# A change to a kernel

A Trainium2 kernel in raw Bass. Each change is traced through the code before it is run; then its result is given, and at the end why.

## The inputs

From the reference program:

~~~python
kernel_name = 'mk_gnn_preln_d4_gnn_r8_4be431'
~~~

The reference program's inputs, by name, type and shape:

~~~text
x: float32 [6250, 128]
src: int32 [106250]
dst: int32 [106250]
edge_attr_128: float32 [106250, 128]
L0_gnn_W1: float32 [128, 128]
L0_gnn_b1: float32 [128]
L0_gnn_W2: float32 [128, 128]
L0_gnn_b2: float32 [128]
L0_gnn_eps: float32 []
L1_gnn_W1: float32 [128, 128]
L1_gnn_b1: float32 [128]
L1_gnn_W2: float32 [128, 128]
L1_gnn_b2: float32 [128]
L1_gnn_gamma: float32 [128]
L1_gnn_beta: float32 [128]
L2_gnn_weight_l: float32 [128, 128]
L2_gnn_weight_r: float32 [128, 128]
L2_gnn_att: float32 [1, 4, 32]
L2_gnn_bias: float32 [128]
L3_gnn_W_gcn: float32 [128, 128]
L3_gnn_b_gcn: float32 [128]
L3_gnn_W_ln: float32 [128, 128]
~~~

## The kernel

This version passes the check below. Parts that the changes do not touch are left out, as marked.

~~~python
from contextlib import ExitStack
import concourse.bass as bass
from concourse import mybir
f32 = mybir.dt.float32
i32 = mybir.dt.int32
ALU = mybir.AluOpType
ACT = mybir.ActivationFunctionType
AX = mybir.AxisListType
P = 128
BIG = 1e30
LN_EPS = 1e-5
BN_EPS = 1e-5
SLOPE = 0.2
HEADS = 4
HF = P // HEADS
GT = 4
RING = 4
CB = 4
class Chain:
    def __init__(self, eng, sem):
        self.eng, self.sem, self.base, self.n = eng, sem, 0, 0
    def at(self, step, per):
        self.n, self.left = step * per + self.base, per
    def done(self, steps, per):
        self.base += steps * per
        self.n = self.base
    def link(self, ins):
        ins.then_inc(self.sem, 1)
        self.n = self.n + 1
        self.eng.wait_ge(self.sem, self.n)
    def one(self, ins):
        self.base += 1
        self.n = self.base
        ins.then_inc(self.sem, 1)
        self.eng.wait_ge(self.sem, self.n)
def build(nc, x, src, dst, edge_attr, g0_w1, g0_b1, g0_w2, g0_b2, g0_eps, g1_w1, g1_b1, g1_w2, g1_b2,
          g1_gamma, g1_beta, g2_wl, g2_wr, g2_att, g2_bias, g3_w, g3_b, g3_wln, out):
    N = x.shape[0]
    E = src.shape[0]
    ITERS = -(-E // (P * GT * RING))
    GROUPS = ITERS * RING
    T = GROUPS * GT
    NB = -(-N // P)
    CHUNKS = -(-(NB + 1) // CB)
    NBP = CHUNKS * CB
    NW = NBP * P
    CHAINS = 32
    SEG = T // CHAINS
    SL = SEG * P
    assert SEG * CHAINS == T and HEADS * CHAINS == P and N + P <= NW and CHUNKS % 2 == 1
    FULL = E // P
    TG = -(-T // P)
    REST = N - (NB - 1) * P
    ctx = ExitStack()
    with ctx:
        def sb(name, shape, dt=f32):
            return ctx.enter_context(nc.sbuf_tensor(name, shape, dt))
        def sem(name):
            return ctx.enter_context(nc.semaphore(name))
        def dram(name, shape, dt=f32):
            return nc.dram_tensor(name, shape, dt, kind="Internal").ap()
# ... lines 62 to 65 left out
        X = sb("X", [P, NBP, P])
        H = sb("H", [P, NBP, P])
        HT = sb("HT", [P, NW + 4])
        AD = sb("AD", [P, 2, NW + 4])
        ACC, DEG = AD[:, 0, :], AD[:, 1, :]
        SRC = sb("SRC", [P, T])
        LD = sb("LD", [P, T])
        WIN = sb("WIN", [1, T], i32)
        EA = sb("EA", [P, RING * GT, P])
        G = sb("G", [P, RING * GT, P])
        MSG = sb("MSG", [P, 2 * GT, P])
        OH = sb("OH", [P, 2 * GT, P])
        OHT = sb("OHT", [P, 2 * GT, P])
        EL = sb("EL", [P, T, HEADS])
        IDX = sb("IDX", [P, RING * GT], i32)
        ident = sb("ident", [P, P])
        iota_row = sb("iota_row", [P, P])
        ones = sb("ones", [P, P])
        W = {n: sb("w_" + n, [P, P]) for n in ("g0_1", "g0_2", "g1_1", "g1_2", "g3", "ln_raw", "ln")}
        WLR = sb("w_lr", [P, 2 * P])
# ... lines 86 to 88 left out
        ST = sb("ST", [P, max(2 * CB, CHUNKS), 6])
        MV = sb("MV", [P, 2 * CB, 2])
        MEAN, VAR, SD, RS, NM = (sb(n, [P, NBP]) for n in ("MEAN", "VAR", "SD", "RS", "NM"))
# ... lines 92 to 96 left out
        PS = ctx.enter_context(nc.psum_tensor("PS", [P, 8, GT * P], f32))
        S, F = HT[:, 0:SL], HT[:, SL:2 * SL]
        NEW = ACC[:, 0:SL + 1]
        KEEP = ACC[:, SL + 1:2 * SL + 2]
# ... lines 101 to 130 left out
        s_ea = [sem(f"edge_rows_loaded_{q}") for q in range(RING)]
# ... lines 132 to 134 left out
        s_msg = sem("messages_ready")
        s_relu = sem("messages_rectified")
        s_oh = sem("onehots_ready")
        s_mm = sem("group_products_done")
        s_add = sem("tile_added")
# ... lines 140 to 169 left out
        s_alc = sem("weights_copied")
        s_az = sem("accumulator_cleared")
        s_out = sem("output_written")
        CREDIT = 4
        mm = lambda g: g + (CREDIT + 1)
# ... lines 175 to 177 left out
        def settle(eng):
            eng.sem_inc(s_settle, 1)
        def window_starts(which, i):
            return nc.values_load_multi_w_load_instructions(
                WIN[0:1, bass.ds(i * (RING * GT), RING * GT)], engines=[which], min_val=0, max_val=N,
                skip_runtime_bounds_check_because="a window starts at a destination, or at N in the padding")[1]
        def chunks(eng, body):
            with eng.Fori(0, CHUNKS // 2) as j:
                body(2 * j, 0)
                body(2 * j + 1, 1)
            body(CHUNKS - 1, 0)
        def nodes(buf, c):
            return buf[:, bass.ds(c * CB, CB), :]
        def wide(buf, c):
            return buf[:, bass.ds(c * (CB * P), CB * P)]
        A0, A1, AB, A3 = range(4)
        G0, G1, GA, G3 = range(4)
        block = ctx.enter_context(nc.Block())
        @block.sync
        def _(sp):
            def edges(view, ap, at):
                full = FULL // P
                last = FULL - full * P
                sp.dma_start(view[:, 0:full, :], ap[0:full * P * P].rearrange("(g p f) -> p g f", p=P, f=P)).then_inc(s_raw, 16)
                sp.dma_start(view[0:last, full, :], ap[full * P * P:FULL * P].rearrange("(p f) -> p f", f=P)).then_inc(s_raw, 16)
                sp.dma_start(view[last:last + 1, full, 0:E - FULL * P], ap[FULL * P:E].unsqueeze(0)).then_inc(s_raw, 16)
            sp.wait_ge(s_pre, 1)
            edges(dst_raw, dst, 0)
# ... lines 206 to 212 left out
            for c, ap in ((B01, g0_b1), (B02, g1_b2), (B11, g1_b1), (B3, g3_b), (GAM, g1_gamma), (BET, g1_beta)):
                sp.dma_start(cols[:, c:c + 1], ap.unsqueeze(1)).then_inc(s_w, 16)
            sp.dma_start(cols[:, ATT:ATT + 1], g2_att.rearrange("a h f -> (h f) a")).then_inc(s_w, 16)
            sp.dma_start(cols[:, E1:E1 + 1], g0_eps.unsqueeze(0).to_broadcast([P, 1])).then_inc(s_w, 16)
            for c, ap in ((0, g0_b2), (1, g2_bias)):
                sp.dma_start(rows[:, c, :], ap.unsqueeze(0)).then_inc(s_w, 16)
            sp.wait_ge(s_raw, 16 * 6)
            body = dst_line[1:T * P + 1]
            whole = T // P
            sp.dma_start(body[0:whole * P * P].rearrange("(g p f) -> p g f", p=P, f=P), dst_raw[:, 0:whole, :]).then_inc(s_line, 16)
            sp.dma_start(body[whole * P * P:T * P].rearrange("(p f) -> p f", f=P), dst_raw[0:T - whole * P, whole, :]).then_inc(s_line, 16)
            sp.dma_start(dst_line[0:1].unsqueeze(0), ends[:, 0:1]).then_inc(s_line, 16)
            sp.dma_start(dst_line[T * P + 1:T * P + 2].unsqueeze(0), ends[:, 1:2]).then_inc(s_line, 16)
            def store_table(n, count):
                view = table[n].rearrange("(b p) f -> p b f", p=P)
                def one(c, _):
                    sp.wait_ge(s_h, c + (CHUNKS * count + 1))
                    sp.dma_start(view[:, bass.ds(c * CB, CB), :], nodes(H, c)).then_inc(s_tab, 16)
                chunks(sp, one)
            store_table(0, 0)
            ea_view = edge_attr[0:FULL * P, :].rearrange("(t p) f -> p t f", p=P)
            def load_ea(i, q, tiles=GT):
                sp.wait_ge(s_msg, i * RING + (q + 1))
                sp.dma_start(EA[:, q * GT:q * GT + tiles, :], ea_view[:, bass.ds(i * (RING * GT) + q * GT, tiles), :]).then_inc(s_ea[q], 16)
            with sp.Fori(0, ITERS - 1) as i:
                for q in range(RING):
                    load_ea(i, q)
            for q in range(RING):
                here = min(GT, FULL - ((ITERS - 1) * RING + q) * GT)
                assert here > 0
                load_ea(ITERS - 1, q, here)
            tail_slot = FULL - (ITERS - 1) * RING * GT
            sp.dma_start(EA[0:E - FULL * P, tail_slot, :], edge_attr[FULL * P:E, :]).then_inc(s_ea[tail_slot // GT], 16)
            store_table(1, 1)
            hl_view = hl_table.rearrange("(b p) f -> p b f", p=P)
            hr_view = table[2].rearrange("(b p) f -> p b f", p=P)
            def store_lr(c, par):
                sp.wait_ge(s_lrc, c + 1)
                sp.dma_start(hl_view[:, bass.ds(c * CB, CB), :], EA[:, par * CB:(par + 1) * CB, :]).then_inc(s_lrt[par], 16)
                sp.dma_start(hr_view[:, bass.ds(c * CB, CB), :], G[:, par * CB:(par + 1) * CB, :]).then_inc(s_lrt[par], 16)
            chunks(sp, store_lr)
            for par in range(2):
                sp.wait_ge(s_lrt[par], lr_stored(par))
            def load_windows(starts, q):
                for k in range(GT):
                    sp.dma_start(EA[:, q * GT + k, :], hl_table[bass.ds(starts[q * GT + k], P), :]).then_inc(s_ea[q], 16)
            def keep_xj(i, q):
                sp.wait_ge(s_gath[q], i * (16 * GT) + 16 * GT * (GA * ITERS + 1))
                sp.dma_start(xj_store[bass.ds(i * RING + q, 1), :, :].rearrange("a p f -> p (a f)"),
                             G[:, q * GT:(q + 1) * GT, :].rearrange("p k f -> p (k f)")).then_inc(s_xj[q], 16)
# ... lines 263 to 273 left out
            sp.wait_ge(s_line, 16 * 4)
            sp.wait_ge(s_zz, GROUPS)
            for off, where in ((1, NEW), (0, KEEP)):
                line = bass.AP(dst_line.tensor, off, [[SL, CHAINS], [1, SL + 1]])
                for h in range(HEADS):
                    sp.dma_start(where[h * CHAINS:(h + 1) * CHAINS, :].bitcast(i32), line).then_inc(s_seg, 16)
            def load_xj(i, q):
                sp.wait_ge(s_msg, i * RING + (GROUPS + q + 1))
                sp.dma_start(EA[:, q * GT:(q + 1) * GT, :].rearrange("p k f -> p (k f)"),
                             xj_store[bass.ds(i * RING + q, 1), :, :].rearrange("a p f -> p (a f)")).then_inc(s_ea[q], 16)
            for q in range(RING):
                sp.wait_ge(s_xj[q], 16 * ITERS)
# ... lines 286 to 289 left out
            def store_g3(c, par):
                sp.wait_ge(s_lrc, c + (CHUNKS + 1))
                sp.dma_start(g3_view[:, bass.ds(c * CB, CB), :], G[:, par * CB:(par + 1) * CB, :]).then_inc(s_lrt[par], 16)
            chunks(sp, store_g3)
            sp.wait_ge(s_x1, CHUNKS)
# ... lines 295 to 298 left out
        def _(pool):
            nc.gpsimd.memset(dst_raw, N)
            nc.gpsimd.memset(src_raw, 0)
            nc.gpsimd.memset(ends[:, 0:1], -1)
            nc.gpsimd.memset(ends[:, 1:2], N + 1)
            nc.gpsimd.memset(X[:, NB - 1:NBP, :], 0.0)
            nc.gpsimd.memset(ones[:], 1.0)
            nc.gpsimd.memset(consts[:, 0:1], LN_EPS)
            nc.gpsimd.memset(consts[:, 1:2], 1.0)
            nc.gpsimd.memset(att4[:], 0.0)
            nc.gpsimd.iota(iota_row[:], [[1, P]], base=0, channel_multiplier=0, allow_small_or_imprecise_dtypes=True)
            nc.gpsimd.memset(AD[:], 0.0)
            nc.gpsimd.memset(HT[:], 0.0)
            nc.gpsimd.memset(ident[:], 0.0).then_inc(s_pre, 1)
            pool.wait_ge(s_pre, 1)
            nc.gpsimd.affine_select(out=ident[:], in_=ident[:], compare_op=ALU.not_equal, fill=1.0, base=0,
                                    pattern=[[-1, P]], channel_multiplier=1).then_inc(s_pre, 1)
            def gather(n, before, ready):
                for s, value in ready:
                    pool.wait_ge(s, value)
                with pool.Fori(0, ITERS) as i:
                    for q in range(RING):
                        before(i, q)
                        pool.wait_ge(s_idx, i * RING + (n * GROUPS + q + 1))
                        settle(pool)
                        for k in range(GT):
                            slot = q * GT + k
                            nc.gpsimd.indirect_dma_start(
                                G[:, slot, :], None, table[n],
                                bass.IndirectOffsetOnAxis(IDX[:, slot:slot + 1], 0)).then_inc(s_gath[q], 16)
            gather(G0, lambda i, q: pool.wait_ge(s_msg, i * RING + (q + 1)), [(s_tab, 16 * CHUNKS)])
            gather(G1, lambda i, q: pool.wait_ge(s_mm, mm(i * RING + (q - RING + A1 * GROUPS))), [(s_tab, 32 * CHUNKS)])
            def attention_slot(i, q):
                pool.wait_ge(s_xj[q], i * 16)
                pool.wait_ge(s_el, i * RING + (q + 1))
            gather(GA, attention_slot, [(s_lrt[par], lr_stored(par)) for par in range(2)])
            gather(G3, lambda i, q: pool.wait_ge(s_mm, mm(i * RING + (q - RING + A3 * GROUPS))), [(s_lrt[par], g3_stored(par)) for par in range(2)])
        @block.scalar
        def _(act):
            chain = Chain(act, s_achain)
            act.sem_inc(s_el, CREDIT)
            def indices(n, i, q):
                act.wait_ge(s_gath[q], i * (16 * GT) + 16 * GT * n * ITERS)
                nc.scalar.copy(IDX[:, q * GT:(q + 1) * GT], SRC[:, bass.ds(i * (RING * GT) + q * GT, GT)]).then_inc(s_idx, 1)
            def turns(n, body):
                for q in range(RING):
                    indices(n, 0, q)
                with act.Fori(0, ITERS - 1) as i:
                    for q in range(RING):
                        body(i, q)
                        indices(n, i + 1, q)
                for q in range(RING):
                    body(ITERS - 1, q)
            def norm_rows(n):
                act.wait_ge(s_var, (n + 1) * CHUNKS)
                nc.scalar.activation(SD[:], VAR[:], ACT.Sqrt, bias=consts[:, 0:1]).then_inc(s_sd, 1)
                act.wait_ge(s_ln, n + 1)
                if n:
                    act.wait_ge(s_tab, 16 * CHUNKS * min(n, 2))
                def one(c, _):
                    for k in range(CB):
                        last = nc.scalar.activation(
                            H[:, bass.ds(c * CB + k, 1), :].rearrange("p a f -> p (a f)"),
                            X[:, bass.ds(c * CB + k, 1), :].rearrange("p a f -> p (a f)"),
                            ACT.Relu, bias=NM[:, bass.ds(c * CB + k, 1)], scale=RS[:, bass.ds(c * CB + k, 1)])
                    last.then_inc(s_h, 1)
                chunks(act, one)
            def copy_ht(n):
                def one(c, par):
                    act.wait_ge(s_tp, c + (n * CHUNKS + 1))
                    nc.scalar.copy(wide(HT, c), PS[:, par, :]).then_inc(s_ht, 1)
                chunks(act, one)
            def hidden_chunk(n, bias, c, par):
                act.wait_ge(s_m1, c + (n * CHUNKS + 1))
                nc.scalar.activation(MSG[:, par * GT:(par + 1) * GT, :].rearrange("p k f -> p (k f)"), PS[:, 4 + par, :],
                                     ACT.Relu, bias=cols[:, bias:bias + 1]).then_inc(s_z, 1)
# ... lines 375 to 377 left out
            def rectify(i, q):
                act.wait_ge(s_msg, i * RING + (CREDIT + q + 1))
                m = MSG[:, (q % 2) * GT:(q % 2 + 1) * GT, :]
                nc.scalar.activation(m, m, ACT.Relu).then_inc(s_relu, 1)
# ... lines 382 to 386 left out
            def output1(c, par):
                hidden_chunk(1, B11, c, par)
                act.wait_ge(s_yp, c + 1)
                nc.scalar.activation(wide(ACC, c), PS[:, 6 + par, :], ACT.Identity, bias=cols[:, B02:B02 + 1]).then_inc(s_y, 1)
            chunks(act, output1)
            act.wait_ge(s_bva, 1)
# ... lines 393 to 395 left out
            def batch_norm(c, _):
                nc.scalar.activation(wide(ACC, c), wide(ACC, c), ACT.Identity, bias=small[:, 3:4], scale=small[:, 2:3]).then_inc(s_bn, 1)
            chunks(act, batch_norm)
            norm_rows(2)
            copy_ht(2)
            def stage_lr(c, par):
                act.wait_ge(s_lrp, c + 1)
                nc.scalar.copy(EA[:, par * CB:(par + 1) * CB, :].rearrange("p (b s) f -> p b s f", s=2),
                               PS[:, 4 + 2 * par:6 + 2 * par, :].rearrange("p b (s w f) -> p b w s f", s=2, w=2)[:, :, 0])
                nc.scalar.copy(G[:, par * CB:(par + 1) * CB, :].rearrange("p (b s) f -> p b s f", s=2),
                               PS[:, 4 + 2 * par:6 + 2 * par, :].rearrange("p b (s w f) -> p b w s f", s=2, w=2)[:, :, 1]).then_inc(s_lrc, 1)
# ... lines 407 to 414 left out
            def copy_oht(i, q):
                b = q % 2
                act.wait_ge(s_ohtp, i * RING + (q + 1))
                nc.scalar.copy(OHT[:, b * GT:(b + 1) * GT, :].rearrange("p k f -> p (k f)"), PS[:, b, :]).then_inc(s_oht, 1)
            def copy_logits(i, q):
                b = q % 2
                act.wait_ge(s_lg, i * RING + (q + 1))
                nc.scalar.copy(EL[:, bass.ds(i * (RING * GT) + q * GT, GT), :],
                               PS[:, 4 + b, 0:GT * HEADS].rearrange("p (k h) -> p k h", h=HEADS)).then_inc(s_el, 1)
            def attend(i, q):
                if q < RING - 1:
                    copy_oht(i, q + 1)
                elif not isinstance(i, int):
                    copy_oht(i + 1, 0)
                b = q % 2
                act.wait_ge(s_zz, i * RING + (q + 1))
                nc.scalar.mul(MSG[:, b * GT:(b + 1) * GT, :].rearrange("p k f -> p (k f)"), PS[:, 2 + b, :], SLOPE).then_inc(s_sl, 1)
                copy_logits(i, q)
            copy_oht(0, 0)
            turns(GA, attend)
            for n, g in enumerate(range(0, SEG, GT)):
                w = min(GT, SEG - g)
                act.wait_ge(s_sc, n + 1)
                nc.scalar.copy(S[:, g * P:(g + w) * P], PS[:, n % 2, 0:w * P]).then_inc(s_scc, 1)
            act.wait_ge(s_sub, 1)
            nc.scalar.activation(S, S, ACT.Exp).then_inc(s_exp, 1)
            norm_rows(3)
            def stage_g3(c, par):
                nc.scalar.copy(G[:, par * CB:(par + 1) * CB, :].rearrange("p k f -> p (k f)"), PS[:, 4 + par, :]).then_inc(s_lrc, 1)
                nc.scalar.copy(wide(ACC, c), PS[:, 6 + par, :]).then_inc(s_ht, 1)
            for c in (0, 1):
                act.wait_ge(s_lrp, CHUNKS + c + 1)
                stage_g3(c, c)
            with act.Fori(1, CHUNKS // 2) as j:
                for par in range(2):
                    act.wait_ge(s_lrt[par], j * 16 + lr_stored(par))
# ... lines 451 to 456 left out
            def hidden3(c, par):
                act.wait_ge(s_dv, c + 1)
                nc.scalar.activation(MSG[:, par * GT:(par + 1) * GT, :], MSG[:, par * GT:(par + 1) * GT, :],
                                     ACT.Relu, bias=cols[:, B3:B3 + 1]).then_inc(s_z, 1)
            chunks(act, hidden3)
        @block.vector
        def _(dve):
# ... lines 464 to 468 left out
            chain.one(nc.vector.tensor_copy(dst_f, dst_raw))
            nc.vector.tensor_tensor(loc_f, dst_f, dst_f[:, :, 0:1].to_broadcast([P, TG, P]), ALU.subtract).then_inc(s_f, 1)
            dve.wait_ge(s_tp0, 1)
            nc.vector.tensor_copy(SRC[:], PS[:, 0:2, :].rearrange("p b f -> p (b f)")[:, 0:T])
# ... lines 473 to 483 left out
            NORM_LINKS = 2
            def norm_stats(c, par):
                settle(dve)
                for k in range(CB):
                    last = nc.vector.bn_stats(ST[:, par * CB + k, :], X[:, bass.ds(c * CB + k, 1), :].rearrange("p a f -> p (a f)"))
                chain.link(last)
                settle(dve)
                for k in range(CB):
                    last = nc.vector.bn_aggr(MV[:, par * CB + k, :], ST[:, par * CB + k, :])
                chain.link(last)
                nc.vector.tensor_copy(MEAN[:, bass.ds(c * CB, CB)], MV[:, par * CB:(par + 1) * CB, 0])
                return nc.vector.tensor_copy(VAR[:, bass.ds(c * CB, CB)], MV[:, par * CB:(par + 1) * CB, 1])
            def norm_scales(n):
                dve.wait_ge(s_sd, n + 1)
                chain.one(nc.vector.reciprocal(RS[:], SD[:]))
                nc.vector.scalar_tensor_tensor(NM[:], MEAN[:], -1.0, RS[:], ALU.mult, ALU.mult).then_inc(s_ln, 1)
            dve.wait_ge(s_x, 32)
            def first_norm(c, par):
                chain.at(c, NORM_LINKS)
                norm_stats(c, par).then_inc(s_var, 1)
# ... lines 504 to 506 left out
            def start0(c, par):
                dve.wait_ge(s_tp, c + 1)
                nc.vector.tensor_scalar(wide(ACC, c), PS[:, par, :], cols[:, E1:E1 + 1], None, ALU.mult).then_inc(s_acc0, 1)
            chunks(dve, start0)
            iota_b = iota_row[:].unsqueeze(1).to_broadcast([P, GT, P])
            def onehot(i, q, a):
                b = q % 2
                where = LD[:, bass.ds(i * (RING * GT) + q * GT, GT)].unsqueeze(2).to_broadcast([P, GT, P])
                nc.vector.tensor_tensor(OH[:, b * GT:(b + 1) * GT, :], iota_b, where, ALU.is_equal).then_inc(s_oh, 1)
            def add(i, q, a, starts, degrees=False):
                b = q % 2
                first = i * (RING * GT) + q * GT
                dve.wait_ge(s_mm, mm(i * RING + (q + a * GROUPS)))
                for k in range(GT):
                    dve.wait_ge(s_add, first + (a * T + GT * CREDIT + k))
                    if degrees:
                        w = AD[:, :, bass.ds(starts[q * GT + k], P)]
                        nc.vector.tensor_tensor(w, w, PS[:, 2 * b:2 * b + 2, k * P:(k + 1) * P], ALU.add).then_inc(s_add, 1)
                    else:
                        w = ACC[:, bass.ds(starts[q * GT + k], P)]
                        nc.vector.tensor_tensor(w, w, PS[:, 2 * b, k * P:(k + 1) * P], ALU.add).then_inc(s_add, 1)
            def turns(produce, consume):
                produce(0, 0)
                with dve.Fori(0, ITERS - 1) as i:
                    starts = window_starts(mybir.EngineType.DVE, i)
                    for q in range(RING):
                        produce(*((i, q + 1) if q < RING - 1 else (i + 1, 0)))
                        consume(i, q, starts)
                starts = window_starts(mybir.EngineType.DVE, ITERS - 1)
                for q in range(RING):
                    if q < RING - 1:
                        produce(ITERS - 1, q + 1)
                    consume(ITERS - 1, q, starts)
            def free2(i, q, a):
                dve.wait_ge(s_mm, mm(i * RING + (q - 2 + a * GROUPS)))
            def message0(i, q):
                b = q % 2
                free2(i, q, A0)
                dve.wait_ge(s_gath[q], i * (16 * GT) + 16 * GT)
                extra = 16 if q == tail_q and isinstance(i, int) and i == ITERS - 1 else 0
                dve.wait_ge(s_ea[q], i * 16 + (16 + extra))
                nc.vector.tensor_tensor(MSG[:, b * GT:(b + 1) * GT, :], G[:, q * GT:(q + 1) * GT, :],
                                        EA[:, q * GT:(q + 1) * GT, :], ALU.add).then_inc(s_msg, 1)
                onehot(i, q, A0)
            tail_q = (FULL - (ITERS - 1) * RING * GT) // GT
            turns(message0, lambda i, q, starts: add(i, q, A0, starts))
            def rows_and_norm(n, norm=True):
                links = NORM_LINKS + 1
                def one(c, par):
                    chain.at(c, links)
                    dve.wait_ge(s_m2, c + (n * CHUNKS + 1))
                    ins = nc.vector.tensor_tensor(nodes(X, c).rearrange("p b f -> p (b f)"),
                                                  nodes(X, c).rearrange("p b f -> p (b f)"), PS[:, 6 + par if n != 1 else 4 + par, :], ALU.add)
                    chain.link(ins)
                    norm_stats(c, par).then_inc(s_var, 1)
                chunks(dve, one)
                chain.done(CHUNKS, links)
                norm_scales(n + 1)
            rows_and_norm(0)
            def start1(c, _):
                dve.wait_ge(s_ht, c + 1)
                nc.vector.tensor_copy(wide(ACC, c), wide(HT, c)).then_inc(s_acc0, 1)
            chunks(dve, start1)
            def produce1(i, q):
                free2(i, q, A1)
                onehot(i, q, A1)
# ... lines 573 to 589 left out
            def produce_a(i, q):
                dve.wait_ge(s_ohtp, i * RING + (q + 1 - 2)) if (isinstance(i, int) and i * RING + q >= 2) or not isinstance(i, int) else None
                onehot(i, q, 2)
            def leaky(i, q, _):
                b = q % 2
                dve.wait_ge(s_sl, i * RING + (q + 1))
                m = MSG[:, b * GT:(b + 1) * GT, :].rearrange("p k f -> p (k f)")
                nc.vector.tensor_tensor(m, m, PS[:, 2 + b, :], ALU.max).then_inc(s_lk, 1)
            turns(produce_a, leaky)
            el_view = EL[:].rearrange("p (j g) h -> p g h j", g=SEG)
            dve.wait_ge(s_el, GROUPS + CREDIT)
            nc.vector.tensor_copy(F.rearrange("p (g h j) -> p g h j", g=SEG, h=HEADS), el_view).then_inc(s_sort, 1)
            dve.wait_ge(s_seg, 16 * 2 * HEADS)
            new_i, keep_i = NEW.bitcast(i32), KEEP.bitcast(i32)
            chain.one(nc.vector.tensor_tensor(NEW, new_i, keep_i, ALU.not_equal))
            chain.one(nc.vector.tensor_scalar(KEEP, NEW, -1.0, 1.0, ALU.mult, ALU.add))
            chain.one(nc.vector.tensor_scalar(NEW, NEW, -BIG, None, ALU.mult))
            dve.wait_ge(s_scc, -(-SEG // GT))
            resolved = [0]
            local = H[:, 0:SEG, :].rearrange("p b f -> p (b f)")
            def scan(gate, data, join, outward, backward, initial):
# ... lines 611 to 625 left out
                nc.vector.tensor_copy(carry_rows[:, 0:P].rearrange("p (h j) -> p h j", h=HEADS),
                                      carry[:, :, 1:CHAINS + 1] if backward else carry[:, :, 0:CHAINS]).then_inc(s_ci, 1)
                dve.wait_ge(s_cit, resolved[0])
                chain.one(nc.vector.tensor_copy(small[:, 2:3], PS[:, 7, 0:1]))
                return turn, gate, data, small[:, 2:3], outward, join
            def finish(to, turn, gate, data, first, outward, join):
                chain.one(nc.vector.tensor_tensor_scan(turn(to), turn(gate), turn(data), first, outward, join))
            ahead, behind = NEW[:, 1:SL + 1], NEW[:, 0:SL]
# ... lines 634 to 636 left out
            dve.wait_ge(s_exp, 1)
            finish(F, *scan(KEEP[:, 0:SL], S, ALU.add, ALU.mult, False, 0.0))
            finish(F, *scan(ahead, F, ALU.max, ALU.add, True, -BIG))
            chain.one(nc.vector.tensor_scalar(F, F, 1e-16, None, ALU.max))
            chain.one(nc.vector.reciprocal(F, F))
            nc.vector.tensor_tensor(S, S, F, ALU.mult).then_inc(s_al, 1)
            chain.one(nc.vector.memset(ACC, 0.0))
            for n, g in enumerate(range(0, SEG, GT)):
                w = min(GT, SEG - g)
                dve.wait_ge(s_alt, n + 1)
                last = nc.vector.tensor_copy(el_view[:, g:g + w], PS[:, n % 2, 0:w * P].rearrange("p (g h j) -> p g h j", g=w, h=HEADS))
                last.then_inc(s_alc, 1)
            dve.wait_ge(s_alc, -(-SEG // GT))
            def message_b(i, q):
                b = q % 2
                free2(i, q, AB)
                dve.wait_ge(s_ea[q], i * 16 + ea_before(q) + 16)
                weight = EL[:, bass.ds(i * (RING * GT) + q * GT, GT), :].rearrange("p k h -> p (k h)").unsqueeze(2).to_broadcast([P, GT * HEADS, HF])
                nc.vector.tensor_tensor(MSG[:, b * GT:(b + 1) * GT, :].rearrange("p k (h f) -> p (k h) f", h=HEADS),
                                        EA[:, q * GT:(q + 1) * GT, :].rearrange("p k (h f) -> p (k h) f", h=HEADS),
                                        weight, ALU.mult).then_inc(s_msg, 1)
                onehot(i, q, 3)
            def ea_before(q):
                return 16 * ITERS + (16 if q == tail_q else 0) + 16 * GT * ITERS
            turns(message_b, lambda i, q, starts: add(i, q, AB, starts))
            rows_and_norm(2)
            def scale3(c, par):
                dve.wait_ge(s_tp, c + (3 * CHUNKS + 1))
                nc.vector.tensor_tensor(wide(HT, c), PS[:, par, :], wide(DEG, c), ALU.mult).then_inc(s_acc0, 1)
            chunks(dve, scale3)
            def produce3(i, q):
                free2(i, q, A3)
                onehot(i, q, 4)
            dve.wait_ge(s_ht, 3 * CHUNKS)
            turns(produce3, lambda i, q, starts: add(i, q, A3, starts))
            dve.wait_ge(s_add, added(4 * GROUPS - 1))
            def times_dinv(c, par):
                nc.vector.tensor_tensor(MSG[:, par * GT:(par + 1) * GT, :].rearrange("p k f -> p (k f)"),
                                        wide(ACC, c), wide(DEG, c), ALU.mult).then_inc(s_dv, 1)
            links = 1
            def last_rows(c, par):
                chain.at(c, links)
                times_dinv(c, par)
                dve.wait_ge(s_m2, c + (3 * CHUNKS + 1))
                h, xr = (nodes(v, c).rearrange("p b f -> p (b f)") for v in (H, X))
                chain.link(nc.vector.tensor_tensor(h, h, PS[:, 6 + par, :], ALU.add))
                nc.vector.scalar_tensor_tensor(xr, h, 0.0, xr, ALU.max, ALU.add).then_inc(s_x1, 1)
# ... lines 684 to 686 left out
        def _(pe):
# ... lines 688 to 697 left out
            pe.wait_ge(s_w, 16 * 18)
            nc.tensor.transpose(PS[:, 6, 0:P], W["ln_raw"][:], ident[:]).then_inc(s_tp0, 1)
            pe.wait_ge(s_ix, 2)
            def block_of(buf, c, k):
                at = (c * CB + k) * P
                return buf[:, at:at + P]
            def transpose_h(n, taken, per):
                for c in range(CHUNKS):
                    pe.wait_ge(s_h, n * CHUNKS + c + 1)
                    if c >= 2:
                        for s, before in taken:
                            pe.wait_ge(s, before + c - 1)
                    for k in range(CB):
                        last = nc.tensor.transpose(PS[:, c % 2, k * P:(k + 1) * P], H[:, c * CB + k, :], ident[:])
                    last.then_inc(s_tp, 1)
            def aggregate(a, ready, degrees=False, rows_of=lambda q: (MSG, (q % 2) * GT)):
                with pe.Fori(0, ITERS) as i:
                    for q in range(RING):
                        b = q % 2
                        pe.wait_ge(s_add, added(i * RING + (q - 2 + a * GROUPS)))
                        ready(i, q)
                        buf, at = rows_of(q)
# ... lines 720 to 722 left out
                        if degrees:
                            last = nc.tensor.matmul(PS[:, 2 * b + 1, :], ones[:], OH[:, b * GT:(b + 1) * GT, :].rearrange("p k f -> p (k f)"),
                                                    start=True, stop=True)
                        last.then_inc(s_mm, 1)
            def ohs(n, i, q):
                pe.wait_ge(s_oh, i * RING + (n * GROUPS + q + 1))
            transpose_h(0, [(s_acc0, 0)], 1)
            pe.wait_ge(s_acc0, CHUNKS)
            def ready0(i, q):
                ohs(0, i, q)
                pe.wait_ge(s_relu, i * RING + (q + 1))
            aggregate(A0, ready0)
            def perceptron_in(n, w):
                def one(c):
                    if c >= 2:
                        pe.wait_ge(s_z, n * CHUNKS + c - 1)
                    nc.tensor.matmul(PS[:, 4 + c % 2, :], W[w][:], ACC[:, c * CB * P:(c + 1) * CB * P], start=True, stop=True).then_inc(s_m1, 1)
                return one
            def bias_rows(bank, which, stop=False):
                nc.tensor.matmul(PS[:, bank, :].rearrange("p (k f) -> p k f", f=P), ones[0:1, :], rows[0:1, which, :].unsqueeze(1).to_broadcast([1, CB, P]),
                                 start=True, stop=stop)
            pe.wait_ge(s_add, added(GROUPS - 1))
            first = perceptron_in(0, "g0_1")
            first(0)
# ... lines 747 to 760 left out
            def ready1(i, q):
                ohs(1, i, q)
                pe.wait_ge(s_gath[q], i * (16 * GT) + 16 * GT * (G1 * ITERS + 1))
            aggregate(A1, ready1, True, lambda q: (G, q * GT))
            pe.wait_ge(s_add, added(2 * GROUPS - 1))
            first = perceptron_in(1, "g1_1")
            first(0)
# ... lines 768 to 785 left out
            for c in range(CHUNKS):
# ... lines 787 to 789 left out
                for k in range(CB):
                    last = nc.tensor.matmul(PS[:, 4 + 2 * (c % 2) + k // 2, (k % 2) * 2 * P:(k % 2 + 1) * 2 * P],
                                            block_of(HT, c, k), WLR[:], start=True, stop=True)
                last.then_inc(s_lrp, 1)
            pe.wait_ge(s_lrc, CHUNKS)
            def flip(i, q):
                b = q % 2
                ohs(2, i, q)
                if not (isinstance(i, int) and i * RING + q < 2):
                    pe.wait_ge(s_oht, i * RING + (q + 1 - 2))
                for k in range(GT):
                    last = nc.tensor.transpose(PS[:, b, k * P:(k + 1) * P], OH[:, b * GT + k, :], ident[:])
                last.then_inc(s_ohtp, 1)
            def sums(i, q):
                b = q % 2
                pe.wait_ge(s_oht, i * RING + (q + 1))
                pe.wait_ge(s_ea[q], i * (16 * GT) + (16 * ITERS + (16 if q == tail_q else 0) + 16 * GT))
                pe.wait_ge(s_gath[q], i * (16 * GT) + 16 * GT * (GA * ITERS + 1))
                if not (isinstance(i, int) and i * RING + q < 2):
                    pe.wait_ge(s_lk, i * RING + (q + 1 - 2))
                for k in range(GT):
                    to = PS[:, 2 + b, k * P:(k + 1) * P]
                    nc.tensor.matmul(to, EA[:, q * GT + k, :], OHT[:, b * GT + k, :], start=True, stop=False)
                    last = nc.tensor.matmul(to, G[:, q * GT + k, :], ident[:], start=False, stop=True)
                last.then_inc(s_zz, 1)
                pe.wait_ge(s_lk, i * RING + (q + 1))
                pe.wait_ge(s_el, i * RING + (q + 1 + CREDIT - 2))
                for k in range(GT):
                    last = nc.tensor.matmul(PS[:, 4 + b, k * HEADS:(k + 1) * HEADS], MSG[:, b * GT + k, :], att4[:], start=True, stop=True)
                last.then_inc(s_lg, 1)
            tail_q = (FULL - (ITERS - 1) * RING * GT) // GT
            flip(0, 0)
            flip(0, 1)
            sums(0, 0)
            flip(0, 2)
            sums(0, 1)
            flip(0, 3)
            sums(0, 2)
            flip(1, 0)
            sums(0, 3)
            with pe.Fori(1, ITERS - 1) as i:
                for q in range(RING):
                    flip(*((i, q + 1) if q < RING - 1 else (i + 1, 0)))
                    sums(i, q)
            for q in range(RING):
                if q < RING - 1:
                    flip(ITERS - 1, q + 1)
                sums(ITERS - 1, q)
            pe.wait_ge(s_sort, 1)
            for n, g in enumerate(range(0, SEG, GT)):
                if n >= 2:
                    pe.wait_ge(s_scc, n - 1)
                for k in range(min(GT, SEG - g)):
                    last = nc.tensor.transpose(PS[:, n % 2, k * P:(k + 1) * P], F[:, (g + k) * P:(g + k + 1) * P], ident[:])
                last.then_inc(s_sc, 1)
            for n in range(4):
                pe.wait_ge(s_cr, n + 1)
                nc.tensor.transpose(PS[0:1, 6, 0:P], small[:, 0:1], ident[:])
                nc.tensor.transpose(PS[0:1, 6, P:2 * P], small[:, 1:2], ident[:]).then_inc(s_crt, 1)
                pe.wait_ge(s_ci, n + 1)
                nc.tensor.transpose(PS[:, 7, 0:1], carry_rows[:, 0:P], ident[0:1, 0:1]).then_inc(s_cit, 1)
            pe.wait_ge(s_al, 1)
            for n, g in enumerate(range(0, SEG, GT)):
                if n >= 2:
                    pe.wait_ge(s_alc, n - 1)
                for k in range(min(GT, SEG - g)):
                    last = nc.tensor.transpose(PS[:, n % 2, k * P:(k + 1) * P], S[:, (g + k) * P:(g + k + 1) * P], ident[:])
                last.then_inc(s_alt, 1)
            pe.wait_ge(s_alc, -(-SEG // GT))
            def ready_b(i, q):
                ohs(3, i, q)
                pe.wait_ge(s_msg, i * RING + (GROUPS + CREDIT + q + 1))
            aggregate(AB, ready_b)
            pe.wait_ge(s_add, added(3 * GROUPS - 1))
            for c in range(CHUNKS):
                if c >= 2:
                    pe.wait_ge(s_var, 3 * CHUNKS + c - 1)
                bias_rows(6 + c % 2, 1)
                for k in range(CB):
                    last = nc.tensor.matmul(PS[:, 6 + c % 2, k * P:(k + 1) * P], block_of(ACC, c, k), ident[:], start=False, stop=k == CB - 1)
                last.then_inc(s_m2, 1)
            transpose_h(3, [(s_acc0, 2 * CHUNKS)], 1)
            for c in range(CHUNKS):
                pe.wait_ge(s_acc0, 2 * CHUNKS + c + 1)
                if c >= 2:
                    pe.wait_ge(s_lrc, CHUNKS + c - 1)
                    pe.wait_ge(s_ht, 2 * CHUNKS + c - 1)
                for k in range(CB):
                    nc.tensor.matmul(PS[:, 4 + c % 2, k * P:(k + 1) * P], block_of(HT, c, k), W["g3"][:], start=True, stop=True)
                nc.tensor.matmul(PS[:, 6 + c % 2, :], W["g3"][:], HT[:, c * CB * P:(c + 1) * CB * P], start=True, stop=True).then_inc(s_lrp, 1)
            def ready3(i, q):
                ohs(4, i, q)
                pe.wait_ge(s_gath[q], i * (16 * GT) + 16 * GT * (G3 * ITERS + 1))
            aggregate(A3, ready3, False, lambda q: (G, q * GT))
            for c in range(CHUNKS):
                pe.wait_ge(s_z, 2 * CHUNKS + c + 1)
# ... lines 886 to 890 left out
_INS = ["x", "src", "dst", "edge_attr_128", "L0_gnn_W1", "L0_gnn_b1", "L0_gnn_W2", "L0_gnn_b2", "L0_gnn_eps",
        "L1_gnn_W1", "L1_gnn_b1", "L1_gnn_W2", "L1_gnn_b2", "L1_gnn_gamma", "L1_gnn_beta", "L2_gnn_weight_l",
        "L2_gnn_weight_r", "L2_gnn_att", "L2_gnn_bias", "L3_gnn_W_gcn", "L3_gnn_b_gcn", "L3_gnn_W_ln"]
def kernel(**inputs):
# ... lines 895 to 900 left out
    for name in _INS:
        a = _np.ascontiguousarray(inputs[name])
        arrays[f"in_{name}_dram"] = a
        args.append(nc.dram_tensor(f"in_{name}_dram", a.shape, _mybir.dt.from_np(a.dtype), kind="ExternalInput").ap())
    shape = _np.shape(inputs["x"])
    args.append(nc.dram_tensor("out_0_dram", shape, _mybir.dt.float32, kind="ExternalOutput").ap())
# ... lines 907 to 910 left out
~~~

## The check

Each version is built for the chip and then run in the instruction-level simulator with its race detector on. The run must end, and the outputs must be finite and agree with the reference within bounds. A version can fail by a data race, a semaphore race, a deadlock, NaN or inf, wrong values, a read of memory that it has not written, or a refusal by the build. The simulator fills memory that was never written with NaN and refuses most reads of bytes that still belong to an earlier tile.

## Change 1, to the kernel above

~~~diff
--- before.py
+++ after.py
@@ -190,6 +190,9 @@
             return buf[:, bass.ds(c * CB, CB), :]
         def wide(buf, c):
             return buf[:, bass.ds(c * (CB * P), CB * P)]
+        tail_slot = FULL - (ITERS - 1) * RING * GT
+        def ea_before(q):
+            return 16 * ITERS + (16 if q == tail_slot // GT else 0) + 16 * GT * ITERS
         A0, A1, AB, A3 = range(4)
         G0, G1, GA, G3 = range(4)
         block = ctx.enter_context(nc.Block())
@@ -241,7 +244,6 @@
                 here = min(GT, FULL - ((ITERS - 1) * RING + q) * GT)
                 assert here > 0
                 load_ea(ITERS - 1, q, here)
-            tail_slot = FULL - (ITERS - 1) * RING * GT
             sp.dma_start(EA[0:E - FULL * P, tail_slot, :], edge_attr[FULL * P:E, :]).then_inc(s_ea[tail_slot // GT], 16)
             store_table(1, 1)
             hl_view = hl_table.rearrange("(b p) f -> p b f", p=P)
@@ -332,6 +334,16 @@
                 pool.wait_ge(s_xj[q], i * 16)
                 pool.wait_ge(s_el, i * RING + (q + 1))
             gather(GA, attention_slot, [(s_lrt[par], lr_stored(par)) for par in range(2)])
+            pool.wait_ge(s_alc, -(-SEG // GT))
+            with pool.Fori(0, ITERS) as i:
+                for q in range(RING):
+                    b = q % 2
+                    pool.wait_ge(s_mm, mm(i * RING + (q - 2 + AB * GROUPS)))
+                    pool.wait_ge(s_ea[q], i * 16 + (ea_before(q) + 16))
+                    weight = EL[:, bass.ds(i * (RING * GT) + q * GT, GT), :].rearrange("p k h -> p (k h)").unsqueeze(2).to_broadcast([P, GT * HEADS, HF])
+                    nc.gpsimd.tensor_tensor(MSG[:, b * GT:(b + 1) * GT, :].rearrange("p k (h f) -> p (k h) f", h=HEADS),
+                                            EA[:, q * GT:(q + 1) * GT, :].rearrange("p k (h f) -> p (k h) f", h=HEADS),
+                                            weight, ALU.mult).then_inc(s_msg, 1)
             gather(G3, lambda i, q: pool.wait_ge(s_mm, mm(i * RING + (q - RING + A3 * GROUPS))), [(s_lrt[par], g3_stored(par)) for par in range(2)])
         @block.scalar
         def _(act):
@@ -340,10 +352,14 @@
             def indices(n, i, q):
                 act.wait_ge(s_gath[q], i * (16 * GT) + 16 * GT * n * ITERS)
                 nc.scalar.copy(IDX[:, q * GT:(q + 1) * GT], SRC[:, bass.ds(i * (RING * GT) + q * GT, GT)]).then_inc(s_idx, 1)
-            def turns(n, body):
+            def turns(n, body, peel=0):
                 for q in range(RING):
                     indices(n, 0, q)
-                with act.Fori(0, ITERS - 1) as i:
+                for i in range(peel):
+                    for q in range(RING):
+                        body(i, q)
+                        indices(n, i + 1, q)
+                with act.Fori(peel, ITERS - 1) as i:
                     for q in range(RING):
                         body(i, q)
                         indices(n, i + 1, q)
@@ -424,14 +440,18 @@
             def attend(i, q):
                 if q < RING - 1:
                     copy_oht(i, q + 1)
-                elif not isinstance(i, int):
+                elif not isinstance(i, int) or i < ITERS - 1:
                     copy_oht(i + 1, 0)
                 b = q % 2
                 act.wait_ge(s_zz, i * RING + (q + 1))
                 nc.scalar.mul(MSG[:, b * GT:(b + 1) * GT, :].rearrange("p k f -> p (k f)"), PS[:, 2 + b, :], SLOPE).then_inc(s_sl, 1)
-                copy_logits(i, q)
+                if q > 0:
+                    copy_logits(i, q - 1)
+                elif not isinstance(i, int) or i > 0:
+                    copy_logits(i - 1, RING - 1)
             copy_oht(0, 0)
-            turns(GA, attend)
+            turns(GA, attend, 1)
+            copy_logits(ITERS - 1, RING - 1)
             for n, g in enumerate(range(0, SEG, GT)):
                 w = min(GT, SEG - g)
                 act.wait_ge(s_sc, n + 1)
@@ -518,12 +538,13 @@
                 first = i * (RING * GT) + q * GT
                 dve.wait_ge(s_mm, mm(i * RING + (q + a * GROUPS)))
                 for k in range(GT):
-                    dve.wait_ge(s_add, first + (a * T + GT * CREDIT + k))
+                    dve.wait_ge(s_add, first + (a * T + GT * CREDIT + k - (a == AB)))
                     if degrees:
                         w = AD[:, :, bass.ds(starts[q * GT + k], P)]
                         nc.vector.tensor_tensor(w, w, PS[:, 2 * b:2 * b + 2, k * P:(k + 1) * P], ALU.add).then_inc(s_add, 1)
                     else:
-                        w = ACC[:, bass.ds(starts[q * GT + k], P)]
+                        to = HT if a == AB and k % 2 else ACC
+                        w = to[:, bass.ds(starts[q * GT + k], P)]
                         nc.vector.tensor_tensor(w, w, PS[:, 2 * b, k * P:(k + 1) * P], ALU.add).then_inc(s_add, 1)
             def turns(produce, consume):
                 produce(0, 0)
@@ -543,12 +564,11 @@
                 b = q % 2
                 free2(i, q, A0)
                 dve.wait_ge(s_gath[q], i * (16 * GT) + 16 * GT)
-                extra = 16 if q == tail_q and isinstance(i, int) and i == ITERS - 1 else 0
+                extra = 16 if q == (tail_slot // GT) and isinstance(i, int) and i == ITERS - 1 else 0
                 dve.wait_ge(s_ea[q], i * 16 + (16 + extra))
                 nc.vector.tensor_tensor(MSG[:, b * GT:(b + 1) * GT, :], G[:, q * GT:(q + 1) * GT, :],
                                         EA[:, q * GT:(q + 1) * GT, :], ALU.add).then_inc(s_msg, 1)
                 onehot(i, q, A0)
-            tail_q = (FULL - (ITERS - 1) * RING * GT) // GT
             turns(message0, lambda i, q, starts: add(i, q, A0, starts))
             def rows_and_norm(n, norm=True):
                 links = NORM_LINKS + 1
@@ -647,17 +667,11 @@
                 last = nc.vector.tensor_copy(el_view[:, g:g + w], PS[:, n % 2, 0:w * P].rearrange("p (g h j) -> p g h j", g=w, h=HEADS))
                 last.then_inc(s_alc, 1)
             dve.wait_ge(s_alc, -(-SEG // GT))
+            nc.vector.memset(HT[:], 0.0).then_inc(s_az, 1)
+            dve.wait_ge(s_az, 1)
             def message_b(i, q):
-                b = q % 2
                 free2(i, q, AB)
-                dve.wait_ge(s_ea[q], i * 16 + ea_before(q) + 16)
-                weight = EL[:, bass.ds(i * (RING * GT) + q * GT, GT), :].rearrange("p k h -> p (k h)").unsqueeze(2).to_broadcast([P, GT * HEADS, HF])
-                nc.vector.tensor_tensor(MSG[:, b * GT:(b + 1) * GT, :].rearrange("p k (h f) -> p (k h) f", h=HEADS),
-                                        EA[:, q * GT:(q + 1) * GT, :].rearrange("p k (h f) -> p (k h) f", h=HEADS),
-                                        weight, ALU.mult).then_inc(s_msg, 1)
                 onehot(i, q, 3)
-            def ea_before(q):
-                return 16 * ITERS + (16 if q == tail_q else 0) + 16 * GT * ITERS
             turns(message_b, lambda i, q, starts: add(i, q, AB, starts))
             rows_and_norm(2)
             def scale3(c, par):
@@ -803,7 +817,7 @@
             def sums(i, q):
                 b = q % 2
                 pe.wait_ge(s_oht, i * RING + (q + 1))
-                pe.wait_ge(s_ea[q], i * (16 * GT) + (16 * ITERS + (16 if q == tail_q else 0) + 16 * GT))
+                pe.wait_ge(s_ea[q], i * (16 * GT) + (16 * ITERS + (16 if q == (tail_slot // GT) else 0) + 16 * GT))
                 pe.wait_ge(s_gath[q], i * (16 * GT) + 16 * GT * (GA * ITERS + 1))
                 if not (isinstance(i, int) and i * RING + q < 2):
                     pe.wait_ge(s_lk, i * RING + (q + 1 - 2))
@@ -812,29 +826,32 @@
                     nc.tensor.matmul(to, EA[:, q * GT + k, :], OHT[:, b * GT + k, :], start=True, stop=False)
                     last = nc.tensor.matmul(to, G[:, q * GT + k, :], ident[:], start=False, stop=True)
                 last.then_inc(s_zz, 1)
+            def logits(i, q):
+                b = q % 2
                 pe.wait_ge(s_lk, i * RING + (q + 1))
                 pe.wait_ge(s_el, i * RING + (q + 1 + CREDIT - 2))
                 for k in range(GT):
                     last = nc.tensor.matmul(PS[:, 4 + b, k * HEADS:(k + 1) * HEADS], MSG[:, b * GT + k, :], att4[:], start=True, stop=True)
                 last.then_inc(s_lg, 1)
-            tail_q = (FULL - (ITERS - 1) * RING * GT) // GT
+            def attend(i, q):
+                if q < RING - 1:
+                    flip(i, q + 1)
+                elif not isinstance(i, int) or i < ITERS - 1:
+                    flip(i + 1, 0)
+                sums(i, q)
+                if q > 0:
+                    logits(i, q - 1)
+                elif not isinstance(i, int) or i > 0:
+                    logits(i - 1, RING - 1)
             flip(0, 0)
-            flip(0, 1)
-            sums(0, 0)
-            flip(0, 2)
-            sums(0, 1)
-            flip(0, 3)
-            sums(0, 2)
-            flip(1, 0)
-            sums(0, 3)
+            for q in range(RING):
+                attend(0, q)
             with pe.Fori(1, ITERS - 1) as i:
                 for q in range(RING):
-                    flip(*((i, q + 1) if q < RING - 1 else (i + 1, 0)))
-                    sums(i, q)
+                    attend(i, q)
             for q in range(RING):
-                if q < RING - 1:
-                    flip(ITERS - 1, q + 1)
-                sums(ITERS - 1, q)
+                attend(ITERS - 1, q)
+            logits(ITERS - 1, RING - 1)
             pe.wait_ge(s_sort, 1)
             for n, g in enumerate(range(0, SEG, GT)):
                 if n >= 2:
@@ -866,7 +883,9 @@
                     pe.wait_ge(s_var, 3 * CHUNKS + c - 1)
                 bias_rows(6 + c % 2, 1)
                 for k in range(CB):
-                    last = nc.tensor.matmul(PS[:, 6 + c % 2, k * P:(k + 1) * P], block_of(ACC, c, k), ident[:], start=False, stop=k == CB - 1)
+                    to = PS[:, 6 + c % 2, k * P:(k + 1) * P]
+                    nc.tensor.matmul(to, block_of(ACC, c, k), ident[:], start=False, stop=False)
+                    last = nc.tensor.matmul(to, block_of(HT, c, k), ident[:], start=False, stop=k == CB - 1)
                 last.then_inc(s_m2, 1)
             transpose_h(3, [(s_acc0, 2 * CHUNKS)], 1)
             for c in range(CHUNKS):
~~~

### Trace

1. Hunks in order:
   - `tail_slot` and `ea_before` are hoisted to `build`, and the sync copy is removed.
   - Pool gains a loop that writes `MSG` from `EA` and `EL`, waits on s_alc, s_mm and s_ea, and increments s_msg.
   - ACT `turns` gains `peel`. ACT `attend` copies the logits one group late.
   - DVE `add` for AB alternates ACC and HT, with its s_add wait lowered by 1.
   - `tail_q` becomes `tail_slot // GT`.
   - DVE gains a memset of HT on s_az and drops the AB message.
   - PE splits `logits` from `sums`, runs it one group late, and rolls the peeled first trip into a loop.
   - The final AB product adds an HT block beside each ACC block, in banks 6 and 7.

2. Names. Does any reader meet an undefined name? `tail_slot` needs FULL, ITERS, RING and GT, all set at the top of `build`. The sync tail DMA, DVE, PE and Pool all see it by closure. It equals the old expression and `tail_slot // GT` equals the old `tail_q`. Closed for the printed uses.

3. Pool loop, input waits. The removed DVE block waited on s_mm through `free2`, then on `s_ea[q]`.
   - Pool has `mm(i * RING + (q - 2 + AB * GROUPS))`, the same as `free2`, so MSG half b is free once product g-2 is done.
   - Its s_ea value is `i * 16 + (ea_before(q) + 16)`. That is 16*ITERS for edge rows, 16 if q holds the tail, 64*ITERS for windows, then 16 per xj load. This is unchanged.
   - EL is written by DVE's `el_view` copies. `pool.wait_ge(s_alc, -(-SEG // GT))` needs all of them.
   - Earlier MSG users in attention (ACT mul, DVE max, PE logits) precede s_alc: PE reaches the `s_sc` transposes only after its last logits, and DVE's scan and s_al follow.

   All inputs are ordered.

4. Pool loop, output side. s_msg is now raised by Pool in the second phase. DVE's GROUPS increments end in phase A0, long before s_alc, so no wait can mix the two.
   - With CREDIT 4, load_xj for group g waits for GROUPS+g+1, which means message g-4 is done, so its EA slot is free.
   - PE `ready_b` waits for GROUPS+CREDIT+g+1, which is message g itself.
   - The operands are three SBUF tensors. The Trainium skill's GPSIMD page bars PSUM for that engine, and none is used. The weight is a step-0 broadcast of [P,16,32].
   - Pool cores work on their own partitions and the two MSG halves alternate, so neighbouring Pool instructions share no written bytes.

5. Can Pool block something it feeds? Before the loop, gather GA has issued everything. Afterwards G3 needs g3_stored, which comes later than AB through norm_rows(3). load_xj needs s_xj from the attention phase and s_msg from Pool with four credits. For g=0..3 the credits let the loads go, and g=4 needs message 0. No cycle.

6. DVE one-hots. `message_b` keeps `free2` and the increment of s_oh. OH half b is reused after product g-2. The EA wait moved with its reader. Nothing missing.

7. AB adds. Take i=0, q=0, base = 2T+16.
   - k=0 waits base-1 and writes ACC; k=1 waits base and writes HT; k=2 waits base+1 and writes ACC; k=3 waits base+2 and writes HT.
   - Add k therefore requires adds through k-2 done. The only one possibly in flight is k-1, which is in the other buffer.
   - Across groups, k=3 (HT) then k=0 (ACC) still alternate, and the same holds in a middle trip and the last.
   - The increments come from one engine whose queue is FIFO, so a count names a prefix.
   - PE reuses bank 2b after added(g-2), which counts all four. The first A3 add uses the full wait again.

   So dropping one count is exactly covered by the buffer split.

8. HT clear. HT held S and F. PE's transposes of S finish before s_alt, DVE copies from that, and DVE waits s_alc in full; ACT's Exp is behind s_exp. Then `memset(HT[:], 0.0).then_inc(s_az, 1)` and a wait follow. Could s_az already stand at 1? No printed line increments it; a left-out DVE region could, but no guess is made. Windows start at N at most and N+P <= NW, so they stay inside HT.

9. Final product. `bias_rows` starts bank 6+c%2 with all 512 columns. ACC and HT blocks follow with start=False, both against ident, so the sum is ACC^T + HT^T + bias. HT blocks reach NW columns, all cleared. The `added(3 * GROUPS - 1)` wait covers both buffers. Later, scale3 overwrites HT after rows_and_norm(2), which waited on every s_m2, so the PE reads are complete. Correct sum.

10. Attention pipeline, PE. Step g runs flip(g+1), sums(g), logits(g-1).
    - g=0: flip(0,0) before, then flip 1, sums 0, no logits.
    - g=3: flip(1,0), sums 3, logits 2.
    - g=4 in Fori with i=1: flip 5, sums 4, logits(0,3)=3.
    - Last: sums, logits of the one before, then the trailing `logits(ITERS - 1, RING - 1)`.

    Each group occurs once.

11. Attention pipeline, ACT. Step g runs copy_oht(g+1), mul g, copy_logits(g-1). Does mul g overwrite MSG[b] before logits g-2 read it? Step g-1 ran copy_logits(g-2), which waits s_lg >= g-1, so logits g-2 are finished. The peel keeps i-1 at 0 or above in the loop. The trailing copy serves the last group.

12. Banks and deadlock. logits(g-1) waits for logits copies through g-3; ACT does those by step g-2. sums(g) into bank 2+b waits for leaky g-2, which needs mul g-2. copy_oht(g+1) overwrites OHT read by sums(g-1); flip(g+1) is issued after sums(g-1), and the Trainium skill's TensorE page states matmuls complete in program order.
    - Gather g+4 waits s_el >= g+5, hence copy g, made in ACT step g+1, which needs only gather g+1.
    - ACT's `indices` for g+4 waits for gather g, already needed by s_zz.
    - DVE leaky g needs mul g only.

    No cycle in trips 0, middle or last. The window loader's own wait is left out; s_zz or s_el there would both have slack.

13. Forecast. No fault found. The riskiest new access is the Pool write into MSG, closed by the s_alc wait and the `s_mm` wait for g-2. The next is the relaxed add, closed by the ACC/HT alternation. What remains is the unseen use of s_az and the hidden window wait. A pass is expected.

Verdict before the run: it passes the check (chance of passing: 85 in 100).

### Result

The version passed the check.

## Why change 1 passed

A near version deadlocked:

~~~text
DeadlockException: Deadlock detected!
simulate(): machine quiescent with 22 timeline(s) still parked — deadlock:
  core 0 I-2036: parked on SemWait { wait: SyncWait { sync_type: semaphore, id: 151, ant_name: Some("edge_sums_ready"), wait_mode: sem_ge_imm, wait_value: Some(208), wait_reg: None }, receive_overhead_ns: 8 }
  core 0 I-3857: parked on SemWait { wait: SyncWait { sync_type: semaphore, id: 152, ant_name: Some("sloped_sums_ready"), wait_mode: sem_ge_imm, wait_value: Some(208), wait_reg: None }, receive_overhead_ns: 7 }
[cut]
~~~

From that version to this one:

~~~diff
--- before.py
+++ after.py
@@ -441,5 +441,5 @@
                 if q < RING - 1:
                     copy_oht(i, q + 1)
-                elif not isinstance(i, int):
+                elif not isinstance(i, int) or i < ITERS - 1:
                     copy_oht(i + 1, 0)
                 b = q % 2
~~~

The easiest place to break is the peeled first trip of ACT's `turns(GA, attend, 1)`. There `i` is a plain int, yet a next trip follows. At `i=0, q=3` the copy for the next trip's first group must still be made: `elif not isinstance(i, int) or i < ITERS - 1:` does it with `copy_oht(i + 1, 0)`, and excludes only the real last trip.

The near version tested only `not isinstance(i, int)`, so by the code group 4's copy is skipped. Later copies raise s_oht in its place: at group 4, PE's sums wait for 5 and group 5's copy makes 5, so the count stays satisfied while the wrong copy stands behind it. In the last trip no copy is left over. s_oht ends at GROUPS-1, and the last sums, waiting for GROUPS, never start.

The message fits: waits for 208 on "edge_sums_ready" and "sloped_sums_ready", likely s_zz and s_sl at the last group, so GROUPS is 208 and ITERS 52. The cut message names no s_oht wait, and I-2036 may be ACT or sync, which both wait for GROUPS. The rule comes from the code: each wait needs its full number of increments. Before the change ACT's `turns` peeled no first trip, so an int `i` in `attend` meant the last trip.

On a chip. No chip run of this version is shown, and a pass in the simulator leaves that open.

The trace in hindsight. Steps 10 to 12 carried the pass, but none counted ACT's copies across the peeled trip: step 10 counted PE's groups, step 11 the multiplies and logits copies, and step 12 took `copy_oht(g+1)` for granted. The condition that decides the near version was not examined.

Step 2 is false in saying that RING and GT are set at the top of `build`: they are module constants, and its conclusion stands. Step 12 is false in "which needs only gather g+1": ACT's step g+1 waits on s_zz, and those sums also wait on `s_ea[q]`, the window loads. Step 7's "which counts all four" rests on the left-out `added`. Steps 8 and 13 name left-out s_az uses and the window wait; the passing run shows neither broke this version in the simulator.

To carry over. When a loop's first trip is peeled into Python ints, check every `isinstance(i, int)` test that meant the last trip, and count each semaphore's increments against its final wait.
